# A change to a kernel

A Trainium2 kernel in raw Bass. Each change is traced through the code before it is run; then its result is given, and at the end why.

## The inputs

From the reference program:

~~~python
kernel_name = 'mk_cond_resid_d4_seqx_r8_2f5918'
~~~

The reference program's inputs, by name, type and shape:

~~~text
x: float32 [32, 32, 256]
itok_Bx257_0_4111: int32 [32, 257]
itok_B_37_3939: int32 [32]
itok_B_1_198: int32 [32]
itok_B_0_7: int32 [32]
fside_8xS_0: float32 [8, 32]
L0_cond_Wq: float32 [256, 256]
L0_cond_Wk: float32 [128, 256]
L0_cond_Wv: float32 [128, 256]
L0_cond_Wo: float32 [256, 256]
L0_cond_q_norm_scale: float32 [32]
L0_cond_k_norm_scale: float32 [32]
L0_cond_k_blocks: float32 [4112, 4, 16, 32]
L0_cond_v_blocks: float32 [4112, 4, 16, 32]
L1_cond_weights: float32 [200, 32, 32]
L2_cond_weights: float32 [8, 32, 32]
L3_cond_Wg: float32 [256, 1024]
L3_cond_Wu: float32 [256, 1024]
L3_cond_Wd: float32 [1024, 256]
L3_cond_Ag: float32 [8, 256, 16]
L3_cond_Bg: float32 [8, 16, 1024]
L3_cond_Au: float32 [8, 256, 16]
L3_cond_Bu: float32 [8, 16, 1024]
L3_cond_Ad: float32 [8, 1024, 16]
L3_cond_Bd: float32 [8, 16, 256]
~~~

## The kernel

This version passes the check below. Parts that the changes do not touch are left out, as marked.

~~~python
from contextlib import ExitStack
import concourse.bass as bass
import numpy as np
from concourse import mybir
F32 = mybir.dt.float32
F16 = mybir.dt.float16
F32R = mybir.dt.float32r
I32 = mybir.dt.int32
ALU = mybir.AluOpType
ACT = mybir.ActivationFunctionType
AX = mybir.AxisListType
P = 128
B, T, D = 32, 32, 256
H, G, HD = 8, 4, 32
GS = H // G
HALF = HD // 2
BLOCK, WINDOW = 16, 128
NBLK = 257
CACHE_BLOCKS = 16 * NBLK
GB = P // T
NG = B // GB
NPAIR = NG // 2
KD = D // P
SPAN = WINDOW + T
SLOTS = 12
BT = 8
NT = B // BT
BP = BT * SLOTS
BACK = WINDOW // BLOCK
WS = 3
NW = B * WS
KV = 2 * G * HD
BELEMS = G * BLOCK * HD
OLD_ROWS = B * SLOTS * BLOCK
NEW_ROWS = B * T
TILE_ROWS = BP * BLOCK
FF = 1024
NF = FF // P
NR = 128
RANK = 16
SCALE = 256.0 ** -0.5
EPS = 1e-6
THETA = 10000.0
BIG = 2.0 ** 100
TWO_PI = 2.0 * np.pi
PI_PARTS = (6.28125, 0.0019350051879882812, 3.019915981956753e-07)
MAGIC = 1.5 * 2.0 ** 23
PAIR_TOK = 2 * P
JOB = 4 * G * HD
def layout(fields):
    at, where = 0, {}
    for name, n in fields:
        where[name] = (at, at + n)
        at += n
    return where, at
# ... lines 56 to 63 left out
    def put(arr, where, name, v):
        lo, hi = where[name]
        arr[:, lo:hi] = v
# ... lines 67 to 94 left out
    put(c, C32, "wrt_b", s == np.arange(NW)[None, :] // WS)
    put(c, C32, "of_len", np.concatenate([s // GB == np.arange(NG)[None, :], s // BT == np.arange(NT)[None, :],
                                          np.ones((B, 1)), np.eye(B)], axis=1))
    g = np.arange(GB * NG)[None, :]
    put(c, C32, "group", s == (g % NG) * GB + g // NG)
    return a, b, c
FFN_PIECES = (["lora"] + [f"{k}{f}" for f in range(NF) for k in ("gate", "up")]
              + ["down00", "down01", "down10", "down11", "down_lora", "tail"])
STAGES = ["kt", "scores", "pt", "pv", "wo", "mix1", "mix2", "xt"]
LOOP_ORDER = (
    ["lora", "gate0", "up0", "gate1", "up1", ("kt", 0), "gate2", ("scores", 0), "up2", "gate3", "up3", "gate4",
     ("pt", 0), "up4", "gate5", ("pv", 0), "up5", ("wo", 0), "gate6", ("mix1", 0), "up6", ("mix2", 0), "gate7",
     ("xt", 0), ("kt", 1), "up7", ("scores", 1), "down00", "down01", "down10", ("pt", 1), "down11",
     ("pv", 1), "down_lora", ("wo", 1), ("mix1", 1), "tail", ("mix2", 1), ("xt", 1)])
START_ORDER = (
    [("kt", 0), ("kt", 1), ("move", 2), ("load", 3), ("scores", 0), ("scores", 1), ("winner", 1), ("split", "a"),
     ("pt", 0), ("pt", 1), ("winner", 2), ("move", 3), ("split", "gu0"), ("winner", 3), ("rows", 1),
     ("pv", 0), ("pv", 1), ("split", "gu1"), ("wo", 0), ("wo", 1), ("split", "b"), ("mix1", 0), ("mix1", 1),
     ("mix2", 0), ("mix2", 1), ("xt", 0), ("xt", 1)])
FIRST_ORDER = (
    [("use", "a"), "lora", ("use", "b"), ("use", "gu0"), "gate0", "up0", "gate1", "up1", ("split", "ad"), ("place", 1),
     "gate2", "up2", ("split", "d"), ("split", "bd"), "gate3", "up3", ("use", "gu1"), "gate4", "up4", ("kt", 0),
     "gate5", ("scores", 0), "up5", "gate6", "up6", ("pt", 0), "gate7", ("pv", 0), "up7", ("wo", 0), ("use", "d"),
     "down00", ("mix1", 0), "down01", ("mix2", 0), "down10", ("xt", 0), ("kt", 1), "down11", ("scores", 1),
     ("use", "ad"), "down_lora", ("pt", 1), ("use", "bd"), "tail", ("pv", 1), ("wo", 1), ("mix1", 1), ("mix2", 1),
     ("xt", 1)])
SPLITS = {"a": "pool", "gu0": "dve", "gu1": "dve", "b": "pool", "ad": "pool", "d": "pool", "bd": "pool"}
JOBS = [("k", 0), ("k", 4), ("q", 0), ("q", 2), ("q", 4), ("q", 6)]
POOL_JOBS = 3
def build(nc, x, table, lens, cond, subj, side, Wq, Wk, Wv, Wo, qs, ks, kb, vb, w1, w2,
          Wg, Wu, Wd, Ag, Bg, Au, Bu, Ad, Bd, c128, c96, c32, out):
    ctx = ExitStack()
    with ctx:
        def sb(name, shape, dt=F32):
            return ctx.enter_context(nc.sbuf_tensor(name, shape, dt))
        def share(*layers):
            sizes, made = [], []
            for layer in layers:
                with ExitStack() as inner:
                    made.append([inner.enter_context(nc.sbuf_tensor(name, shape, dt)) for name, shape, dt in layer])
                sizes.append(sum(-(-int(np.prod(shape[1:])) * (2 if dt == F16 else 4) // 32) * 8
                                 for _, shape, dt in layer))
            sb(f"place_of_{layers[0][0][0]}", [P, max(sizes)])
            return made
        def sem(name):
            return ctx.enter_context(nc.semaphore(name))
        kv_rows = nc.dram_tensor("kv_rows", (OLD_ROWS + NEW_ROWS, KV), F32, kind="Internal").ap()
        row_table = nc.dram_tensor("row_table", (B, SLOTS * BLOCK), F32, kind="Internal").ap()
        mix_rows = nc.dram_tensor("mix_rows", (2, B, T * T), F32, kind="Internal").ap()
# ... lines 144 to 148 left out
        def c1(name):
            return k128[:, C128[name][0]:C128[name][1]]
        def c9(name):
            return k96[:, C96[name][0]:C96[name][1]]
        def c3(name):
            return k32[:, C32[name][0]:C32[name][1]]
# ... lines 155 to 181 left out
        WEIGHTS = {"a": (a_raw[:, :], a_high[:, :], a_low[:, :]), "b": (b_raw[:, :], b_high[:, :], b_low[:, :]),
# ... lines 183 to 202 left out
        adapt = sb("adapt", [NR, B])
# ... lines 204 to 235 left out
        winner = sb("winner", [BP, NT * BLOCK])
        won = sb("won", [BP, NT * BLOCK])
        rows = sb("rows", [BP, NT * BLOCK])
# ... lines 239 to 248 left out
        R = range(2)
# ... lines 250 to 252 left out
        k_t = [sb(f"k_t{r}", [P, GB, SPAN]) for r in R]
# ... lines 254 to 268 left out
        x3_t = sb("x3_t", [P, KD, 2, P])
        xf_high = sb("xf_high", [P, KD * PAIR_TOK], F32R)
        xf_low = sb("xf_low", [P, KD * PAIR_TOK], F32R)
# ... lines 272 to 281 left out
        bank = [ctx.enter_context(nc.psum_tensor(f"bank{n}", [P, 512], F32)) for n in range(8)]
# ... lines 283 to 345 left out
        kt_psum = sem("kt_psum")
        far_kt_ready = sem("far_kt_ready")
        near_kt_ready = sem("near_kt_ready")
# ... lines 349 to 369 left out
        x3t_ready = sem("x3t_ready")
        xfhigh_ready = sem("xfhigh_ready")
        xf_ready = sem("xf_ready")
# ... lines 373 to 383 left out
        lowdraw_ready = sem("lowdraw_ready")
        lowdhigh_ready = sem("lowdhigh_ready")
        lowd_ready = sem("lowd_ready")
        down_psum = sem("down_psum")
        y_ready = sem("y_ready")
        y_out = sem("y_out")
        def over(ap, axis, n):
            ap = ap.unsqueeze(axis)
            shape = list(ap.shape)
            shape[axis] = n
            return ap.broadcast_to(shape)
        LOW_BANKS, HIGH_BANKS = bank[0:4], bank[4:8]
        FFN_BANKS = bank[4:8]
        SCORE = slice(0, 2 * SPAN)
        block = ctx.enter_context(nc.Block())
        def blocks_of(table, t0, t1):
            v = table.rearrange("(t b) (j o) -> (b j) t o", t=NT, o=BLOCK)[:, t0:t1, :]
            return v.rearrange("p t o -> p (t o)") if t1 - t0 == 1 else v
        def blocks_of_rows(t0, t1):
            v = rows[:, t0 * BLOCK:t1 * BLOCK]
            return v if t1 - t0 == 1 else v.rearrange("p (t o) -> p t o", o=BLOCK)
        @block.sync
        def _(sp):
# ... lines 407 to 419 left out
            def new_rows(i):
                sp.wait_ge(vk_ready, 2 * i + 2)
                sp.wait_ge(job_done, i + 1)
                lo = TILE_ROWS + 4 * i * P
                sp.dma_start(kv_rows[lo:lo + 4 * P, :].rearrange("(g p) c -> p g c", p=P),
                             new_kv[:, 4 * i:4 * i + 4, :]).then_inc(new_out, 16)
            def block_rows(t):
                sp.wait_ge(k_moved, t + 1)
                sp.wait_ge(v_moved, t + 1)
                lo = t * TILE_ROWS + (NEW_ROWS if t else 0)
                sp.dma_start(kv_rows[lo:lo + TILE_ROWS, :].rearrange("(p o) c -> p (o c)", o=BLOCK),
                             kv_blk[:, :, :].rearrange("p o c -> p (o c)")).then_inc(blk_out, 16)
            def rows_out_to_table(t0, t1):
                sp.wait_ge(rows_ready, 1 if t0 == 0 else 2)
                sp.dma_start(blocks_of(row_table, t0, t1), blocks_of_rows(t0, t1)).then_inc(rows_out, 16)
            def rows_back(t1):
                sp.wait_ge(rows_out, 16 if t1 == 1 else 32)
                sp.dma_start(row_b[0:t1 * BT, :], row_table[0:t1 * BT, :]).then_inc(rows_in, 16)
            block_rows(0)
# ... lines 439 to 443 left out
            sp.wait_ge(kv_in[1], 16 * (GB + 1))
            for a, src in enumerate((Ag, Au)):
                for k in range(KD):
                    at = (a * KD + k) * NR
                    sp.dma_start(a_raw[:, at:at + NR].rearrange("p (n r) -> p n r", r=RANK),
                                 src[:, k * P:(k + 1) * P, :].rearrange("n p r -> p n r")).then_inc(w_in["a"], 16)
            sp.wait_ge(job_done, len(JOBS))
            sp.wait_ge(q_ready, NT)
            sp.wait_ge(qt_psum, NT)
            for a, src in enumerate((Bg, Bu)):
                sp.dma_start(b_raw[:, a * FF:(a + 1) * FF], src.rearrange("n r f -> (n r) f")).then_inc(w_in["b"], 16)
            block_rows(2)
            for a, src in enumerate((Wg, Wu)):
                sp.dma_start(gu_raw[:, a * KD:(a + 1) * KD, :], src.rearrange("(k p) f -> p k f", p=P)
                             ).then_inc(w_in["gu"], 16)
            block_rows(3)
            rows_out_to_table(1, NT)
            sp.dma_start(d_raw[:, :].rearrange("p (k d) -> p k d", k=NF), Wd.rearrange("(k p) f -> p k f", p=P)
                         ).then_inc(w_in["d"], 16)
            rows_back(NT)
            for k in range(NF):
                sp.dma_start(ad_raw[:, k * NR:(k + 1) * NR].rearrange("p (n r) -> p n r", r=RANK),
                             Ad[:, k * P:(k + 1) * P, :].rearrange("n p r -> p n r")).then_inc(w_in["ad"], 16)
            sp.dma_start(bd_raw[:, :], Bd.rearrange("n r f -> (n r) f")).then_inc(w_in["bd"], 16)
            def store(m):
                for r in R:
                    sp.wait_ge(y_ready, 2 * m + r + 1)
                    sp.dma_start(out[bass.ds(m * 2 * GB + GB * r, GB), :, :].rearrange("s t d -> (s t) d"),
                                 xs[:, bass.ds(2 * m + r, 1), :].rearrange("p a d -> p (a d)")).then_inc(y_out, 16)
# ... lines 473 to 475 left out
        SPLIT_AT = {name: n + 1 for n, name in enumerate(SPLITS)}
        LOADS = {"a": 2 * KD, "b": 2, "gu0": 2, "gu1": 2, "ad": NF, "d": 1, "bd": 1}
        def take_low(eng, name):
            eng.wait_ge(high_ready, SPLIT_AT[name])
            raw, high, low = WEIGHTS[name]
            eng.tensor_tensor(low, raw, high.bitcast(F32), ALU.subtract).then_inc(split_ready[name], 1)
        @block.gpsimd
        def _(pool):
# ... lines 484 to 491 left out
            def load_blocks(t):
                for dst, src, seen, done in ((k_raw, kb, k_moved, k_in), (v_raw, vb, v_moved, v_in)):
                    if t:
                        pool.wait_ge(seen, t)
                    pool.indirect_dma_start(dst[:, :], None, src.rearrange("n g o d -> n (g o d)"),
                                            bass.IndirectOffsetOnAxis(ap=blk_i[:, t:t + 1], axis=0)).then_inc(done, 16)
# ... lines 498 to 521 left out
            load_blocks(1)
            def prepare(n, r, pair):
                table_rows = kv_rows if pair is not None else kv_rows[0:TILE_ROWS + NEW_ROWS, :]
                if pair is not None:
                    pool.wait_ge(kv_in[r], pair * (GB + 1) * 16)
                pool.tensor_copy(idx[r][:, 0:GB], far_i[:, bass.ds(GB * n, GB)]).then_inc(idx_ready, 1)
                pool.tensor_copy(idx[r][:, GB:GB + 1], near_i[:, bass.ds(n, 1)]).then_inc(idx_ready, 1)
# ... lines 529 to 539 left out
            def spread_q(n, r):
                for h in range(GS):
                    src = q_t[:, bass.ds(n, 1), h, :].rearrange("p a (s t) -> p (a s) t", s=GB)
                    pool.tensor_tensor(q_bd[r][:, :, :, h, :], over(src, 2, 2),
                                       over(over(c1("pair"), 1, GB), 3, T), ALU.mult).then_inc(qbd_ready, 1)
            def spread_w(n, r):
                for w in range(2):
                    src = mix_w[:, w, bass.ds(n, 1), :].rearrange("p a d -> p (a d)")
                    pool.tensor_tensor(w_mix[r][:, w, :, :], over(src, 1, GB), over(c1("sample"), 2, T),
                                       ALU.mult).then_inc(wmix_ready, 1)
# ... lines 550 to 560 left out
            def keep(n, r):
                pool.wait_ge(x3_ready, n + 1)
                pool.tensor_copy(xs[:, bass.ds(n, 1), :].rearrange("p a d -> p (a d)"), x3[r][:, :]).then_inc(x3_kept, 1)
# ... lines 564 to 602 left out
        def _(act):
# ... lines 604 to 615 left out
            def square(j):
                kind, g = JOBS[j]
                ng, src = (4, k_in_f) if kind == "k" else (2, q_in_f)
                if j:
                    act.wait_ge(ssum_ready, j)
                if kind == "q":
                    act.wait_ge(q_ready, g // 2 + 1)
                act.activation(sq[:, :], src[:, g:g + ng, :].rearrange("p t c -> p (t c)"), ACT.Square
                               ).then_inc(sq_ready, 1)
            def root(j):
                act.wait_ge(meansq_ready, j + 1)
                act.activation(rms[:, :], meansq[:, :], ACT.Sqrt).then_inc(rms_ready, 1)
            def take_q(i):
                act.wait_ge(q_psum, i + 1)
                act.copy(q_in_f[:, 2 * i:2 * i + 2, :].rearrange("p t c -> p (t c)"), bank[(5, 6, 1, 2)[i]][:, :]
                         ).then_inc(q_ready, 1)
            def move_k(t):
                act.wait_ge(k_in, 16 * (t + 1))
                if t:
                    act.wait_ge(blk_out, 16 * t)
                act.copy(kv_blk[:, :, 0:G * HD].rearrange("p o (g d) -> p o g d", d=HD),
                         k_raw[:, :].rearrange("p (g o d) -> p o g d", g=G, d=HD)).then_inc(k_moved, 1)
            def take_qt(i):
                act.wait_ge(qt_psum, i + 1)
                act.copy(q_t[:, 2 * i:2 * i + 2, :, :].rearrange("p g h t -> p (g h t)"), bank[3 + i % 2][:, :]
                         ).then_inc(qt_ready, 1)
            def take_vk(i):
                act.wait_ge(vk_psum, i + 1)
                src = bank[1 + i][:, :].rearrange("p (t c) -> p t c", t=2)
                act.copy(new_kv[:, 2 * i:2 * i + 2, G * HD:KV], src[:, :, 0:G * HD])
                act.copy(k_in_f[:, 2 * i:2 * i + 2, :], src[:, :, G * HD:KV]).then_inc(vk_ready, 1)
            take_vk(0)
            take_vk(1)
# ... lines 649 to 684 left out
            def attention(stage, n, r, b, pair):
                first = isinstance(pair, int) and pair == 0
                if stage == "kt":
                    act.wait_ge(kt_psum, n + 1)
                    act.copy(k_t[r][:, :, 0:P], b[0][:, :].rearrange("p (s i) -> p s i", s=GB)).then_inc(far_kt_ready, 1)
                elif stage == "scores":
                    for half in range(2):
                        act.wait_ge(ntop_ready, 2 * n + half + 1)
                        for j in range(4 * half, 4 * half + 4):
                            v = prob[r][:, j // 2, j % 2, :]
                            last = act.activation(v, v, ACT.Exp, bias=ntop[r][:, j:j + 1], scale=SCALE,
                                                  accum_out=den[r][:, j:j + 1])
                        last.then_inc(exp_ready, 1)
                elif stage == "pt":
                    act.wait_ge(pfar_psum, 2 * n + 1)
                    act.copy(p_far[r][:, 0:2, :].rearrange("p s c -> p (s c)"), b[2][:, :]).then_inc(pfar0_ready, 1)
                elif stage == "pv":
                    act.wait_ge(o_psum, n + 1)
                    act.copy(o_t[r][:, :, :, :].rearrange("p h s t -> p s h t"),
                             b[1][:, 0:2 * P].rearrange("p (s h t) -> p s h t", s=GB, h=GS)).then_inc(o_ready, 1)
                elif stage == "xt":
                    act.wait_ge(x3t_psum, n + 1)
                    act.copy(x3_t[:, :, r, :], b[0][:, 0:2 * P].rearrange("p (k t) -> p k t", k=KD)
                             ).then_inc(x3t_ready, 1)
            def take_high(name):
                act.wait_ge(w_in[name[0:2] if name in ("gu0", "gu1") else name], 16 * LOADS[name])
                if name in ("gu0", "gu1"):
                    act.wait_ge(v_moved, NT)
                    act.wait_ge(k_moved, NT)
                if name in ("b", "d"):
                    act.wait_ge(blk_out, 16 * NT)
                act.copy(WEIGHTS[name][1], WEIGHTS[name][0]).then_inc(high_ready, 1)
            def h_high_part(m, f):
                act.wait_ge(hf_ready, NF * m + f + 1)
                act.copy(h_high[:, f, :], hf[f % 2][:, :]).then_inc(hhigh_ready, 1)
            def ffn(piece, m):
                if piece == "lora":
                    act.wait_ge(x3t_ready, 2 * m + 2)
                    act.copy(xf_high[:, :], x3_t[:, :, :, :].rearrange("p k r t -> p (k r t)")
                             ).then_inc(xfhigh_ready, 1)
                elif piece == "up0":
                    act.wait_ge(lowraw_ready, m + 1)
                    act.copy(low_high[:, :], low_raw[:, :]).then_inc(lowhigh_ready, 1)
                if piece.startswith("up"):
                    f = int(piece[2:])
                    act.wait_ge(gu_psum, NF * m + f + 1)
                    act.activation(th[f % 3][:, :], FFN_BANKS[f % 3][:, 0:PAIR_TOK], ACT.Tanh,
                                   scale=0.5).then_inc(tanh_ready, 1)
                    if f:
                        h_high_part(m, f - 1)
                elif piece == "down00":
                    h_high_part(m, NF - 1)
                elif piece == "down_lora":
                    act.wait_ge(lowdraw_ready, m + 1)
                    act.copy(lowd_high[:, :], lowd_raw[:, :]).then_inc(lowdhigh_ready, 1)
            def steps(order, m, pair):
                first_pair = order is START_ORDER
                for step in order:
                    if isinstance(step, str):
                        ffn(step, m)
                    elif step[0] == "split":
                        take_high(step[1])
                    elif step[0] == "move":
                        move_k(step[1])
                    elif step[0] in STAGES:
                        stage, r = step
                        attention(stage, 2 * m + 2 + r, r, HIGH_BANKS if first_pair and r else LOW_BANKS, pair)
# ... lines 752 to 758 left out
        def _(dve):
            count = [0]
            def then(ins):
                count[0] += 1
                ins.then_inc(vector_order, 1)
                dve.wait_ge(vector_order, count[0])
# ... lines 765 to 799 left out
            dve.wait_ge(w_psum, 2)
            dve.tensor_copy(w_vkq[:, :, KV:], bank[6][:, :].rearrange("p (k c) -> p k c", k=KD)).then_inc(w_ready, 1)
            def writers():
                then(dve.tensor_copy(wr_i[:, :], len_all[0:BP, NG + NT:NG + NT + 1]))
# ... lines 804 to 812 left out
            def writer_blocks():
                dve.wait_ge(blk_in, 16 * NT)
                then(dve.tensor_copy(blk_f[:, :], blk_i[:, :]))
                dve.tensor_tensor(wid_sel[:, :, :], over(c9("writer"), 1, NT), over(blk_f[:, :], 2, BT * WS),
                                  ALU.mult).then_inc(widsel_ready, 1)
            def take_w_o():
                dve.wait_ge(w_psum, 3)
                dve.tensor_copy(w_o[:, :, :].rearrange("p h d -> p (h d)"), bank[7][:, :]).then_inc(w_ready, 1)
            def small_tables():
                then(dve.tensor_scalar(thresh[:, :], len_all[:, 16:16 + B], -BIG, BIG * WINDOW, ALU.mult, ALU.add))
                then(dve.tensor_scalar(adapt[:, :], len_all[:, 48:48 + B], c1("adapter"), None, ALU.is_equal))
                for k in range(4):
                    then(dve.tensor_scalar(bits_i[:, k:k + 1], len_i[:, :], k, 1, ALU.logical_shift_right,
                                           ALU.bitwise_and))
                then(dve.tensor_copy(bits[:, :], bits_i[:, :]))
            def move_v(t):
                dve.wait_ge(v_in, 16 * (t + 1))
                if t:
                    dve.wait_ge(blk_out, 16 * t)
                dve.tensor_copy(kv_blk[:, :, G * HD:KV].rearrange("p o (g d) -> p o g d", d=HD),
                                v_raw[:, :].rearrange("p (g o d) -> p o g d", g=G, d=HD)).then_inc(v_moved, 1)
            def norm_rope(j):
                kind, g = JOBS[j]
                n, nh, ng, src = (0, G, 4, k_in_f) if kind == "k" else (1, H, 2, q_in_f)
                dve.wait_ge(sq_ready, j + 1)
                dve.tensor_reduce(ssum[:, :], sq[:, :].rearrange("p (a d) -> p a d", d=HD), AX.X, ALU.add
                                  ).then_inc(ssum_ready, 1)
                dve.wait_ge(ssum_ready, j + 1)
                dve.tensor_scalar(meansq[:, :], ssum[:, :], 1.0 / HD, EPS, ALU.mult, ALU.add).then_inc(meansq_ready, 1)
                if kind == "k":
                    dve.wait_ge(vk_ready, g // 2 + 2)
                else:
                    dve.wait_ge(q_ready, g // 2 + 1)
                x4 = src[:, g:g + ng, :].rearrange("p t (h d) -> p t h d", d=HD)
                s4 = sin_x[:, :].rearrange("p (t h d) -> p t h d", t=ng, d=HD)
                for a in range(2):
                    mine, other = slice(a * HALF, (a + 1) * HALF), slice((1 - a) * HALF, (2 - a) * HALF)
                    then(dve.tensor_tensor(s4[:, :, :, mine], x4[:, :, :, other],
                                           over(rope_s[:, n, g:g + ng, mine], 2, nh), ALU.mult))
                if j < POOL_JOBS:
                    dve.wait_ge(cos_ready, j + 1)
                else:
                    then(dve.tensor_tensor(cos_x[:, :].rearrange("p (t h d) -> p t h d", t=ng, d=HD), x4,
                                           over(rope_c[:, n, g:g + ng, :], 2, nh), ALU.mult))
                then(dve.tensor_tensor(sin_x[:, :], sin_x[:, :], cos_x[:, :], ALU.add))
                dve.wait_ge(rms_ready, j + 1)
                then(dve.reciprocal(rstd[:, :], rms[:, :]))
                r4 = rstd[:, :].rearrange("p (t h) -> p t h", t=ng)
                if kind == "k":
                    last = dve.tensor_tensor(new_kv[:, g:g + 4, 0:G * HD].rearrange("p t (h d) -> p t h d", d=HD),
                                             s4, over(r4, 3, HD), ALU.mult)
                else:
                    if g:
                        dve.wait_ge(qt_psum, g // 2)
                    for h in range(GS):
                        last = dve.tensor_tensor(q_rot[:, :, h, :].rearrange("p t (g d) -> p t g d", d=HD),
                                                 sin_x[:, :].rearrange("p (t g h d) -> p t g h d", t=2, h=GS, d=HD)
                                                 [:, :, :, h, :],
                                                 over(r4.rearrange("p t (g h) -> p t g h", h=GS)[:, :, :, h], 3, HD),
                                                 ALU.mult)
                last.then_inc(job_done, 1)
                dve.wait_ge(job_done, j + 1)
            def find_winners(t):
                then(dve.tensor_scalar(same[:, :], wid_all[:, :], blk_f[:, t:t + 1], None, ALU.is_equal))
                then(dve.tensor_tensor(cand[:, :, :], wr_all[:, :, :], over(same[:, :], 1, BLOCK), ALU.mult))
                then(dve.tensor_reduce(winner[:, t * BLOCK:(t + 1) * BLOCK], cand[:, :, :], AX.X, ALU.max))
            def number_rows(t0, t1):
                c = slice(t0 * BLOCK, t1 * BLOCK)
                own = c9("own")[:, c]
                then(dve.tensor_scalar(won[:, c], winner[:, c], 0.0, None, ALU.is_gt))
                then(dve.scalar_tensor_tensor(winner[:, c], winner[:, c], float(TILE_ROWS - 1), own, ALU.add,
                                              ALU.subtract))
                then(dve.tensor_tensor(winner[:, c], winner[:, c], won[:, c], ALU.mult))
                dve.tensor_tensor(rows[:, c], winner[:, c], own, ALU.add).then_inc(rows_ready, 1)
            def shift_rows(ns):
                width = SLOTS * BLOCK
                for k in (3, 2, 1, 0):
                    width -= 1 << k
                    then(dve.tensor_tensor(row_d[0:ns, 0:width], row_b[0:ns, 1 << k:width + (1 << k)],
                                           row_b[0:ns, 0:width], ALU.subtract))
                    last = dve.scalar_tensor_tensor(row_b[0:ns, 0:width], row_d[0:ns, 0:width], bits[0:ns, k:k + 1],
                                                    row_b[0:ns, 0:width], ALU.mult, ALU.add)
                    if k:
                        then(last)
                last.then_inc(shift_ready, 1)
# ... lines 898 to 926 left out
            dve.tensor_copy(far_i[:, 0:BT], bank[0][:, 0:BT]).then_inc(place_ready, 1)
            dve.tensor_copy(near_i[:, 0:2], bank[0][:, B:B + 2]).then_inc(place_ready, 1)
            dve.tensor_copy(bias[:, :], bank[0][:, B + NG:B + 2 * NG]).then_inc(place_ready, 1)
            norm_rope(3)
            norm_rope(4)
            move_v(1)
            norm_rope(5)
            def row(ap, n):
                return ap[:, bass.ds(n, 1), :].rearrange("p a d -> p (a d)")
            def attention(stage, n, r, b, pair):
                first = isinstance(pair, int) and pair == 0
                if stage == "kt":
                    for s in range(GB):
                        last = dve.scalar_tensor_tensor(mask[r][:, s, :], c1("posbig"),
                                                        thresh[:, bass.ds(GB * n + s, 1)], c1("hide"),
                                                        ALU.subtract, ALU.min)
                    last.then_inc(mask_ready, 1)
                    dve.wait_ge(kt_psum, n + 1)
                    dve.tensor_copy(k_t[r][:, :, P:SPAN], b[1][:, 0:P].rearrange("p (s i) -> p s i", s=GB)
                                    ).then_inc(near_kt_ready, 1)
                elif stage == "scores":
                    dve.wait_ge(mask_ready, n + 1)
                    for half in range(2):
                        dve.wait_ge(scores_psum, 2 * n + half + 1)
                        dve.nop(nofuse=True)
                        for j in range(4 * half, 4 * half + 4):
                            s = (j // 2) % 2
                            last = dve.tensor_tensor_reduce(
                                prob[r][:, j // 2, j % 2, :], b[(2, 0)[half] + j % 2][:, s * SPAN:(s + 1) * SPAN],
                                mask[r][:, j // 2, :], 1.0, -3.0e38, ALU.add, ALU.max, top[r][:, j:j + 1])
                        last.then_inc(top_ready, 1)
                        dve.wait_ge(top_ready, 2 * n + half + 1)
                        q = slice(4 * half, 4 * half + 4)
                        dve.tensor_scalar(ntop[r][:, q], top[r][:, q], -SCALE, None, ALU.mult).then_inc(ntop_ready, 1)
                    for half in range(2):
                        dve.wait_ge(exp_ready, 2 * n + half + 1)
                        q = slice(4 * half, 4 * half + 4)
                        dve.reciprocal(rden[r][:, q], den[r][:, q]).then_inc(rden_ready, 1)
                elif stage == "pt":
                    dve.wait_ge(pfar_psum, 2 * n + 2)
                    dve.tensor_copy(p_far[r][:, 2:4, :].rearrange("p s c -> p (s c)"), b[3][:, :]
                                    ).then_inc(pfar1_ready, 1)
                    dve.wait_ge(pnear_psum, n + 1)
                    dve.tensor_tensor(p_near[r][:, :, :], over(b[0][:, 0:2 * P], 1, GB),
                                      over(c1("sample"), 2, 2 * P), ALU.mult).then_inc(pnear_ready, 1)
                elif stage == "wo":
                    dve.wait_ge(wo_psum, n + 1)
                    dve.tensor_tensor(x1[r][:, :], b[0][:, 0:D], row(xs, n), ALU.add).then_inc(x1_ready, 1)
                elif stage == "mix1":
                    dve.wait_ge(mix1_psum, n + 1)
                    dve.tensor_tensor(x2[r][:, :], b[2][:, 0:D], x1[r][:, :], ALU.add).then_inc(x2_ready, 1)
                elif stage == "mix2":
                    dve.wait_ge(mix2_psum, n + 1)
                    dve.wait_ge(x2_ready, n + 1)
                    if not first:
                        dve.wait_ge(x3_kept, n - 1)
                    dve.scalar_tensor_tensor(x3[r][:, :], b[3][:, 0:D], bias[:, bass.ds(n, 1)], x2[r][:, :],
                                             ALU.add, ALU.add).then_inc(x3_ready, 1)
            def h_low_part(m, f):
                dve.wait_ge(hhigh_ready, NF * m + f + 1)
                dve.tensor_tensor(h_low[:, f, :], hf[f % 2][:, :], h_high[:, f, :].bitcast(F32), ALU.subtract
                                  ).then_inc(h_ready, 1)
            def h_whole(m, f):
                b = FFN_BANKS[f % 3]
                at = NF * m + f + 1
                dve.wait_ge(tanh_ready, at)
                dve.scalar_tensor_tensor(gs[f % 2][:, :], th[f % 3][:, :], 1.0, b[:, 0:PAIR_TOK], ALU.add,
                                         ALU.mult).then_inc(gs_ready, 1)
                dve.wait_ge(gs_ready, at)
                dve.scalar_tensor_tensor(hf[f % 2][:, :], b[:, PAIR_TOK:], 0.5, gs[f % 2][:, :], ALU.mult,
                                         ALU.mult).then_inc(hf_ready, 1)
            def ffn(piece, m):
                if piece == "lora":
                    dve.wait_ge(xfhigh_ready, m + 1)
                    dve.tensor_tensor(xf_low[:, :], x3_t[:, :, :, :].rearrange("p k r t -> p (k r t)"),
                                      xf_high[:, :].bitcast(F32), ALU.subtract).then_inc(xf_ready, 1)
                    dve.wait_ge(low_psum, m + 1)
                    for a in range(2):
                        last = dve.tensor_tensor(
                            low_raw[:, a * PAIR_TOK:(a + 1) * PAIR_TOK].rearrange("p (s t) -> p s t", t=T),
                            FFN_BANKS[3][:, a * PAIR_TOK:(a + 1) * PAIR_TOK].rearrange("p (s t) -> p s t", t=T),
                            over(adapt[:, bass.ds(2 * GB * m, 2 * GB)], 2, T), ALU.mult)
                    last.then_inc(lowraw_ready, 1)
                if piece == "up0":
                    dve.wait_ge(lowhigh_ready, m + 1)
                    dve.tensor_tensor(low_low[:, :], low_raw[:, :], low_high[:, :].bitcast(F32), ALU.subtract
                                      ).then_inc(low_ready, 1)
                if piece.startswith("up"):
                    f = int(piece[2:])
                    h_whole(m, f)
                    if f:
                        h_low_part(m, f - 1)
                elif piece == "down00":
                    h_low_part(m, NF - 1)
                elif piece == "down_lora":
                    dve.wait_ge(lowd_psum, m + 1)
                    dve.tensor_tensor(lowd_raw[:, :].rearrange("p (s t) -> p s t", t=T),
                                      FFN_BANKS[0][:, 0:PAIR_TOK].rearrange("p (s t) -> p s t", t=T),
                                      over(adapt[:, bass.ds(2 * GB * m, 2 * GB)], 2, T), ALU.mult
                                      ).then_inc(lowdraw_ready, 1)
                    dve.wait_ge(lowdhigh_ready, m + 1)
                    dve.tensor_tensor(lowd_low[:, :], lowd_raw[:, :], lowd_high[:, :].bitcast(F32), ALU.subtract
                                      ).then_inc(lowd_ready, 1)
                elif piece == "tail":
                    for r in R:
                        dve.wait_ge(down_psum, 2 * m + r + 1)
                        dve.wait_ge(x3_kept, 2 * m + r + 1)
                        dve.tensor_tensor(row(xs, 2 * m + r), FFN_BANKS[3 - r][:, 0:D], row(xs, 2 * m + r), ALU.add
                                          ).then_inc(y_ready, 1)
            def steps(order, m, pair):
                first_pair = order is START_ORDER
                for step in order:
# ... lines 1039 to 1042 left out
                    elif step[0] == "rows":
                        number_rows(1, NT)
                    elif step[0] == "split" and SPLITS[step[1]] == "dve":
                        take_low(dve, step[1])
                    elif step[0] == "move":
                        move_v(step[1])
                    elif step[0] == "place":
                        dve.wait_ge(rows_in, 32)
                        shift_rows(B)
                        dve.wait_ge(place_psum, 2)
                        dve.tensor_copy(far_i[:, BT:B], bank[0][:, BT:B]).then_inc(place_ready, 1)
                        dve.tensor_copy(near_i[:, 2:NG], bank[0][:, B + 2:B + NG]).then_inc(place_ready, 1)
                    elif step[0] in STAGES:
                        stage, r = step
                        attention(stage, 2 * m + 2 + r, r, HIGH_BANKS if first_pair and r else LOW_BANKS, pair)
            steps(START_ORDER, -1, 0)
# ... lines 1059 to 1064 left out
        def _(pe):
# ... lines 1066 to 1088 left out
            def turn_w_o():
                pe.wait_ge(wo_in, 64)
                for h in range(GS):
                    for a in range(2):
                        last = pe.transpose(bank[7][:, h * D + a * P:h * D + (a + 1) * P], wo_raw[:, a, h, :], ident)
                last.then_inc(w_psum, 1)
            def project(i, dst, cols, done):
                for t in range(2):
                    for k in range(KD):
                        last = pe.matmul(bank[dst][:, t * D:(t + 1) * D], x_t[:, k, 2 * i + t, :], w_vkq[:, k, cols],
                                         start=(k == 0), stop=(k == KD - 1))
                last.then_inc(done, 1)
# ... lines 1101 to 1122 left out
            def turn_q(i):
                pe.wait_ge(job_done, 3 + i)
                if i >= 2:
                    pe.wait_ge(qt_ready, i - 1)
                for t in range(2):
                    for h in range(GS):
                        last = pe.transpose(bank[3 + i % 2][:, (t * GS + h) * P:(t * GS + h + 1) * P],
                                            q_rot[:, t, h, :], ident)
                last.then_inc(qt_psum, 1)
            def place(ns, with_bias):
                n = ns // GB
                pe.transpose(bank[0][:, 0:ns], row_b[0:ns, 0:P], ident[0:ns, 0:ns])
# ... lines 1135 to 1152 left out
            def attention(stage, n, r, b, pair):
                first = isinstance(pair, int) and pair == 0
                if stage == "kt":
                    pe.wait_ge(kv_in[r], (pair + 1) * (GB + 1) * 16)
                    if first:
                        pe.wait_ge(qt_ready, NT)
                    else:
                        pe.wait_ge(x3t_ready, n)
                    for s in range(GB):
                        pe.transpose(b[0][:, s * P:(s + 1) * P], far[r][:, s, 0:G * HD], ident)
                    pe.transpose(b[1][:, 0:P], near[r][:, 0:G * HD], ident).then_inc(kt_psum, 1)
                elif stage == "scores":
                    pe.wait_ge(far_kt_ready, n + 1)
                    pe.wait_ge(near_kt_ready, n + 1)
                    pe.wait_ge(qbd_ready, 2 * n + 2)
                    for half in range(2):
# ... lines 1169 to 1210 left out
                elif stage == "mix2":
                    pe.wait_ge(x2_ready, n + 1)
                    pe.matmul(b[3][:, 0:D], w_mix[r][:, 1, :, :].rearrange("p s d -> p (s d)"), x2[r][:, :],
                              start=True, stop=True).then_inc(mix2_psum, 1)
                elif stage == "xt":
                    pe.wait_ge(x3_ready, n + 1)
                    if not first:
                        pe.wait_ge(xf_ready, pair)
                    for k in range(KD):
                        last = pe.transpose(b[0][:, k * P:(k + 1) * P], x3[r][:, k * P:(k + 1) * P], ident)
                    last.then_inc(x3t_psum, 1)
            def product(dst, w, x, start, stop):
                for n, (a, b) in enumerate(((0, 0), (0, 1), (1, 0))):
                    last = pe.matmul(dst, w[a], x[b], start=start and n == 0, stop=stop and n == 2)
                return last
            def base_product(a, f):
                for k in range(KD):
                    product(FFN_BANKS[f % 3][:, a * PAIR_TOK:(a + 1) * PAIR_TOK],
                            [w[:, a, k, f * P:(f + 1) * P] for w in w_gu], [x[:, k, :] for x in m_xf], k == 0, False)
            def ffn(piece, m):
                if piece == "lora":
                    pe.wait_ge(xf_ready, m + 1)
                    for a in range(2):
                        for k in range(KD):
                            last = product(FFN_BANKS[3][:, a * PAIR_TOK:(a + 1) * PAIR_TOK],
                                           [w[:, a, k, :] for w in w_a], [x[:, k, :] for x in m_xf],
                                           k == 0, k == KD - 1)
                    last.then_inc(low_psum, 1)
                elif piece.startswith("gate") or piece.startswith("up"):
                    a = int(piece.startswith("up"))
                    f = int(piece[-1])
                    if piece == "gate0":
                        for n in range(3):
                            base_product(0, n)
                        pe.wait_ge(low_ready, m + 1)
                    elif a == 0 and f >= 3:
                        pe.wait_ge(hf_ready, NF * m + f - 2)
                        base_product(0, f)
                    elif a:
                        base_product(1, f)
                    last = product(FFN_BANKS[f % 3][:, a * PAIR_TOK:(a + 1) * PAIR_TOK],
                                   [w[:, a, f * P:(f + 1) * P] for w in w_b], [x[:, a, :] for x in m_low], False, True)
                    if a:
                        last.then_inc(gu_psum, 1)
                elif piece == "down_lora":
                    pe.wait_ge(h_ready, NF * m + NF)
                    for k in range(NF):
                        last = product(FFN_BANKS[0][:, 0:PAIR_TOK], [w[:, k, :] for w in w_ad],
                                       [x[:, k, :] for x in m_h], k == 0, k == NF - 1)
                    last.then_inc(lowd_psum, 1)
                elif piece == "tail":
                    for r in R:
                        for k in range(NF - 2, NF):
                            down(r, k)
                    pe.wait_ge(lowd_ready, m + 1)
                    for r in R:
                        product(FFN_BANKS[3 - r][:, 0:D], [x[:, r * P:(r + 1) * P] for x in m_lowd],
                                w_bd, False, True).then_inc(down_psum, 1)
                else:
                    r, third = int(piece[4]), int(piece[5])
                    if r == 0:
                        pe.wait_ge(h_ready, NF * m + 3 * third + 3)
                    for k in range(3 * third, 3 * third + 3):
                        down(r, k)
            def down(r, k):
                product(FFN_BANKS[3 - r][:, 0:D], [x[:, k, r * P:(r + 1) * P] for x in m_h],
                        [w[:, k, :] for w in w_d], k == 0, False)
            def steps(order, m, pair):
                first_pair = order is START_ORDER
                for step in order:
# ... lines 1281 to 1284 left out
                    elif step[0] == "place":
                        pe.wait_ge(shift_ready, 2)
                        pe.wait_ge(x3t_ready, 2)
                        place(B, False)
                        pe.wait_ge(place_ready, 5)
# ... lines 1290 to 1298 left out
NAMES = [("x", "x"), ("itok_Bx257_0_4111", "table"), ("itok_B_37_3939", "lens"), ("itok_B_1_198", "cond"),
# ... lines 1300 to 1304 left out
def kernel(**inputs):
# ... lines 1306 to 1309 left out
    def give(name, a):
        a = np.ascontiguousarray(a)
        arrays[f"in_{name}"] = a
        args[name] = nc.dram_tensor(f"in_{name}", a.shape, mybir.dt.from_np(a.dtype), kind="ExternalInput").ap()
# ... lines 1314 to 1317 left out
    args["out"] = nc.dram_tensor("out", (B, T, D), F32, kind="ExternalOutput").ap()
# ... lines 1319 to 1322 left out
~~~

## The check

Each version is built for the chip and then run in the instruction-level simulator with its race detector on. The run must end, and the outputs must be finite and agree with the reference within bounds. A version can fail by a data race, a semaphore race, a deadlock, NaN or inf, wrong values, a read of memory that it has not written, or a refusal by the build. The simulator fills memory that was never written with NaN and refuses most reads of bytes that still belong to an earlier tile.

## Change 1, to the kernel above

~~~diff
--- before.py
+++ after.py
@@ -98,27 +98,27 @@
     g = np.arange(GB * NG)[None, :]
     put(c, C32, "group", s == (g % NG) * GB + g // NG)
     return a, b, c
-FFN_PIECES = (["lora"] + [f"{k}{f}" for f in range(NF) for k in ("gate", "up")]
+FFN_PIECES = (["lora", "adapt"] + [f"{k}{f}" for f in range(NF) for k in ("gate", "up")]
               + ["down00", "down01", "down10", "down11", "down_lora", "tail"])
-STAGES = ["kt", "scores", "pt", "pv", "wo", "mix1", "mix2", "xt"]
+STAGES = ["kt", "scores", "pt", "pv", "wo", "mix1", "mix2", "xt", "xf"]
 LOOP_ORDER = (
-    ["lora", "gate0", "up0", "gate1", "up1", ("kt", 0), "gate2", ("scores", 0), "up2", "gate3", "up3", "gate4",
-     ("pt", 0), "up4", "gate5", ("pv", 0), "up5", ("wo", 0), "gate6", ("mix1", 0), "up6", ("mix2", 0), "gate7",
-     ("xt", 0), ("kt", 1), "up7", ("scores", 1), "down00", "down01", "down10", ("pt", 1), "down11",
-     ("pv", 1), "down_lora", ("wo", 1), ("mix1", 1), "tail", ("mix2", 1), ("xt", 1)])
+    ["lora", "adapt", "gate0", "up0", "gate1", "up1", ("kt", 0), "gate2", "up2", ("scores", 0), "gate3", "up3",
+     "gate4", "up4", ("pt", 0), "gate5", "up5", ("pv", 0), "gate6", ("wo", 0), "up6", ("mix1", 0),
+     "gate7", ("mix2", 0), "up7", ("xt", 0), ("kt", 1), ("xf", 0), "down00", ("scores", 1), "down01", "down10",
+     "down11", ("pt", 1), "down_lora", ("pv", 1), ("wo", 1), ("mix1", 1), ("mix2", 1), ("xt", 1), ("xf", 1), "tail"])
 START_ORDER = (
-    [("kt", 0), ("kt", 1), ("move", 2), ("load", 3), ("scores", 0), ("scores", 1), ("winner", 1), ("split", "a"),
-     ("pt", 0), ("pt", 1), ("winner", 2), ("move", 3), ("split", "gu0"), ("winner", 3), ("rows", 1),
-     ("pv", 0), ("pv", 1), ("split", "gu1"), ("wo", 0), ("wo", 1), ("split", "b"), ("mix1", 0), ("mix1", 1),
-     ("mix2", 0), ("mix2", 1), ("xt", 0), ("xt", 1)])
+    [("kt", 0), ("kt", 1), ("move", 2), ("load", 3), ("scores", 0), ("scores", 1), ("split", "a"),
+     ("pt", 0), ("pt", 1), ("move", 3), ("winner", 2), ("winner", 3), ("rows", 1), ("pv", 0), ("pv", 1), ("wo", 0),
+     ("wo", 1), ("split", "gu0"), ("mix1", 0), ("mix1", 1), ("split", "gu1"), ("mix2", 0), ("mix2", 1), ("split", "b"),
+     ("xt", 0), ("xt", 1), ("xf", 0), ("xf", 1)])
 FIRST_ORDER = (
-    [("use", "a"), "lora", ("use", "b"), ("use", "gu0"), "gate0", "up0", "gate1", "up1", ("split", "ad"), ("place", 1),
-     "gate2", "up2", ("split", "d"), ("split", "bd"), "gate3", "up3", ("use", "gu1"), "gate4", "up4", ("kt", 0),
-     "gate5", ("scores", 0), "up5", "gate6", "up6", ("pt", 0), "gate7", ("pv", 0), "up7", ("wo", 0), ("use", "d"),
-     "down00", ("mix1", 0), "down01", ("mix2", 0), "down10", ("xt", 0), ("kt", 1), "down11", ("scores", 1),
-     ("use", "ad"), "down_lora", ("pt", 1), ("use", "bd"), "tail", ("pv", 1), ("wo", 1), ("mix1", 1), ("mix2", 1),
-     ("xt", 1)])
-SPLITS = {"a": "pool", "gu0": "dve", "gu1": "dve", "b": "pool", "ad": "pool", "d": "pool", "bd": "pool"}
+    [("use", "a"), "lora", ("shift", 1), "adapt", ("place", 1), ("use", "b"), ("use", "gu0"), "gate0", "up0", "gate1",
+     "up1", "gate2", "up2", ("split", "ad"), "gate3", "up3", ("kt", 0), ("use", "gu1"), "gate4", ("scores", 0), "up4",
+     "gate5", ("split", "d"), "up5", ("pt", 0), "gate6", "up6", ("pv", 0), ("split", "bd"), ("wo", 0),
+     "gate7", ("mix1", 0), "up7", ("mix2", 0), ("use", "d"), "down00", ("xt", 0), ("kt", 1), ("xf", 0), "down01",
+     ("scores", 1), "down10", "down11", ("pt", 1), ("use", "ad"), "down_lora", ("pv", 1), ("wo", 1), ("mix1", 1), ("mix2", 1),
+     ("xt", 1), ("xf", 1), ("use", "bd"), "tail"])
+SPLITS = {"a": "pool", "gu0": "dve", "gu1": "pool", "b": "dve", "ad": "pool", "d": "dve", "bd": "pool"}
 JOBS = [("k", 0), ("k", 4), ("q", 0), ("q", 2), ("q", 4), ("q", 6)]
 POOL_JOBS = 3
 def build(nc, x, table, lens, cond, subj, side, Wq, Wk, Wv, Wo, qs, ks, kb, vb, w1, w2,
@@ -387,6 +387,8 @@
         down_psum = sem("down_psum")
         y_ready = sem("y_ready")
         y_out = sem("y_out")
+        def xf_half(t, r):
+            return t[:, :].rearrange("p (k t) -> p k t", k=KD)[:, :, r * P:(r + 1) * P]
         def over(ap, axis, n):
             ap = ap.unsqueeze(axis)
             shape = list(ap.shape)
@@ -447,12 +449,12 @@
                     at = (a * KD + k) * NR
                     sp.dma_start(a_raw[:, at:at + NR].rearrange("p (n r) -> p n r", r=RANK),
                                  src[:, k * P:(k + 1) * P, :].rearrange("n p r -> p n r")).then_inc(w_in["a"], 16)
+            block_rows(2)
             sp.wait_ge(job_done, len(JOBS))
             sp.wait_ge(q_ready, NT)
             sp.wait_ge(qt_psum, NT)
             for a, src in enumerate((Bg, Bu)):
                 sp.dma_start(b_raw[:, a * FF:(a + 1) * FF], src.rearrange("n r f -> (n r) f")).then_inc(w_in["b"], 16)
-            block_rows(2)
             for a, src in enumerate((Wg, Wu)):
                 sp.dma_start(gu_raw[:, a * KD:(a + 1) * KD, :], src.rearrange("(k p) f -> p k f", p=P)
                              ).then_inc(w_in["gu"], 16)
@@ -704,8 +706,13 @@
                              b[1][:, 0:2 * P].rearrange("p (s h t) -> p s h t", s=GB, h=GS)).then_inc(o_ready, 1)
                 elif stage == "xt":
                     act.wait_ge(x3t_psum, n + 1)
+                    if not first:
+                        act.wait_ge(xf_ready, n - 1)
                     act.copy(x3_t[:, :, r, :], b[0][:, 0:2 * P].rearrange("p (k t) -> p k t", k=KD)
                              ).then_inc(x3t_ready, 1)
+                elif stage == "xf":
+                    act.wait_ge(x3t_ready, n + 1)
+                    act.copy(xf_half(xf_high, r), x3_t[:, :, r, :]).then_inc(xfhigh_ready, 1)
             def take_high(name):
                 act.wait_ge(w_in[name[0:2] if name in ("gu0", "gu1") else name], 16 * LOADS[name])
                 if name in ("gu0", "gu1"):
@@ -718,11 +725,7 @@
                 act.wait_ge(hf_ready, NF * m + f + 1)
                 act.copy(h_high[:, f, :], hf[f % 2][:, :]).then_inc(hhigh_ready, 1)
             def ffn(piece, m):
-                if piece == "lora":
-                    act.wait_ge(x3t_ready, 2 * m + 2)
-                    act.copy(xf_high[:, :], x3_t[:, :, :, :].rearrange("p k r t -> p (k r t)")
-                             ).then_inc(xfhigh_ready, 1)
-                elif piece == "up0":
+                if piece == "up0":
                     act.wait_ge(lowraw_ready, m + 1)
                     act.copy(low_high[:, :], low_raw[:, :]).then_inc(lowhigh_ready, 1)
                 if piece.startswith("up"):
@@ -930,20 +933,21 @@
             norm_rope(3)
             norm_rope(4)
             move_v(1)
+            find_winners(1)
             norm_rope(5)
             def row(ap, n):
                 return ap[:, bass.ds(n, 1), :].rearrange("p a d -> p (a d)")
             def attention(stage, n, r, b, pair):
                 first = isinstance(pair, int) and pair == 0
                 if stage == "kt":
+                    dve.wait_ge(kt_psum, n + 1)
+                    dve.tensor_copy(k_t[r][:, :, P:SPAN], b[1][:, 0:P].rearrange("p (s i) -> p s i", s=GB)
+                                    ).then_inc(near_kt_ready, 1)
                     for s in range(GB):
                         last = dve.scalar_tensor_tensor(mask[r][:, s, :], c1("posbig"),
                                                         thresh[:, bass.ds(GB * n + s, 1)], c1("hide"),
                                                         ALU.subtract, ALU.min)
                     last.then_inc(mask_ready, 1)
-                    dve.wait_ge(kt_psum, n + 1)
-                    dve.tensor_copy(k_t[r][:, :, P:SPAN], b[1][:, 0:P].rearrange("p (s i) -> p s i", s=GB)
-                                    ).then_inc(near_kt_ready, 1)
                 elif stage == "scores":
                     dve.wait_ge(mask_ready, n + 1)
                     for half in range(2):
@@ -982,6 +986,10 @@
                         dve.wait_ge(x3_kept, n - 1)
                     dve.scalar_tensor_tensor(x3[r][:, :], b[3][:, 0:D], bias[:, bass.ds(n, 1)], x2[r][:, :],
                                              ALU.add, ALU.add).then_inc(x3_ready, 1)
+                elif stage == "xf":
+                    dve.wait_ge(xfhigh_ready, n + 1)
+                    dve.tensor_tensor(xf_half(xf_low, r), x3_t[:, :, r, :], xf_half(xf_high, r).bitcast(F32),
+                                      ALU.subtract).then_inc(xf_ready, 1)
             def h_low_part(m, f):
                 dve.wait_ge(hhigh_ready, NF * m + f + 1)
                 dve.tensor_tensor(h_low[:, f, :], hf[f % 2][:, :], h_high[:, f, :].bitcast(F32), ALU.subtract
@@ -996,10 +1004,7 @@
                 dve.scalar_tensor_tensor(hf[f % 2][:, :], b[:, PAIR_TOK:], 0.5, gs[f % 2][:, :], ALU.mult,
                                          ALU.mult).then_inc(hf_ready, 1)
             def ffn(piece, m):
-                if piece == "lora":
-                    dve.wait_ge(xfhigh_ready, m + 1)
-                    dve.tensor_tensor(xf_low[:, :], x3_t[:, :, :, :].rearrange("p k r t -> p (k r t)"),
-                                      xf_high[:, :].bitcast(F32), ALU.subtract).then_inc(xf_ready, 1)
+                if piece == "adapt":
                     dve.wait_ge(low_psum, m + 1)
                     for a in range(2):
                         last = dve.tensor_tensor(
@@ -1046,9 +1051,10 @@
                         take_low(dve, step[1])
                     elif step[0] == "move":
                         move_v(step[1])
-                    elif step[0] == "place":
+                    elif step[0] == "shift":
                         dve.wait_ge(rows_in, 32)
                         shift_rows(B)
+                    elif step[0] == "place":
                         dve.wait_ge(place_psum, 2)
                         dve.tensor_copy(far_i[:, BT:B], bank[0][:, BT:B]).then_inc(place_ready, 1)
                         dve.tensor_copy(near_i[:, 2:NG], bank[0][:, B + 2:B + NG]).then_inc(place_ready, 1)
@@ -1214,8 +1220,6 @@
                               start=True, stop=True).then_inc(mix2_psum, 1)
                 elif stage == "xt":
                     pe.wait_ge(x3_ready, n + 1)
-                    if not first:
-                        pe.wait_ge(xf_ready, pair)
                     for k in range(KD):
                         last = pe.transpose(b[0][:, k * P:(k + 1) * P], x3[r][:, k * P:(k + 1) * P], ident)
                     last.then_inc(x3t_psum, 1)
@@ -1229,7 +1233,9 @@
                             [w[:, a, k, f * P:(f + 1) * P] for w in w_gu], [x[:, k, :] for x in m_xf], k == 0, False)
             def ffn(piece, m):
                 if piece == "lora":
-                    pe.wait_ge(xf_ready, m + 1)
+                    pe.wait_ge(xf_ready, 2 * m + 2)
+                    if not (isinstance(m, int) and m == 0):
+                        pe.wait_ge(y_ready, 2 * m - 1)
                     for a in range(2):
                         for k in range(KD):
                             last = product(FFN_BANKS[3][:, a * PAIR_TOK:(a + 1) * PAIR_TOK],
@@ -1241,6 +1247,8 @@
                     f = int(piece[-1])
                     if piece == "gate0":
                         for n in range(3):
+                            if n == 2 and not (isinstance(m, int) and m == 0):
+                                pe.wait_ge(y_ready, 2 * m)
                             base_product(0, n)
                         pe.wait_ge(low_ready, m + 1)
                     elif a == 0 and f >= 3:
@@ -1266,7 +1274,7 @@
                     for r in R:
                         product(FFN_BANKS[3 - r][:, 0:D], [x[:, r * P:(r + 1) * P] for x in m_lowd],
                                 w_bd, False, True).then_inc(down_psum, 1)
-                else:
+                elif piece.startswith("down"):
                     r, third = int(piece[4]), int(piece[5])
                     if r == 0:
                         pe.wait_ge(h_ready, NF * m + 3 * third + 3)
~~~

### Trace

1. The hunks, in order.
 - Order lists: "adapt" follows "lora"; a stage "xf" is added; "tail" moves behind ("xf", 1); ("shift", 1) is parted from ("place", 1). `SPLITS` gives gu1 to pool, and b and d to dve.
 - `xf_half`: a [P, KD, P] view of `xf_high` or `xf_low`.
 - sync: `block_rows(2)` moves ahead of the b loads.
 - act: "xt" gains `xf_ready >= n - 1`; "xf" copies one half of `xf_high`; the whole-tile copy in "lora" goes.
 - dve: `find_winners(1)` moves ahead of `norm_rope(5)`; in "kt" the near copy precedes the masks; "xf" writes half of `xf_low`; the low product is read in "adapt"; shift and place are separate branches.
 - pe: "xt" loses `xf_ready >= pair`; "lora" waits `xf_ready >= 2m+2` and `y_ready >= 2m-1`; "gate0" waits `y_ready >= 2m` before n = 2; the final branch tests for "down".

2. Shape of the new views. `x3_t` is [P, 2, 2, 128]. The old flattening "p (k r t)" puts (k, r, t) at 256k + 128r + t. `xf_half` splits 512 columns into k = 2 by 256 and takes `r * P:(r + 1) * P`, the same addresses. Both operands are [128, 2, 128] in SBUF, read and written by ACT and DVE; the F32R bitcast keeps 4 bytes.

3. Counts of the new stage. n = 2m + 2 + r, so START (m = -1) gives n = 0, 1; FIRST gives 2, 3; a loop trip with m = 1 gives 4, 5. Each n adds one to `x3t_ready`, `xfhigh_ready` and `xf_ready`, and DVE waits `xfhigh_ready, n + 1`. PE lora at m = 0 wants 2, at m = 1 wants 4, at m = 3 wants 8: exactly both halves of pair m.

4. Can ACT overwrite `xf_high` while PE still reads pair m? The half for n = 2m+2 is written after ACT's `x3t_psum >= n + 1`. In LOOP_ORDER ("xt", 0) stands after "up7", and in FIRST_ORDER after "up7" and "down00". The last readers of xf are the gate and up products; the Trainium skill states that matmuls start and complete in program order, so the transpose's increment follows those reads. DVE's write of `xf_low` comes through `xfhigh_ready` after that.

5. The wait removed from PE "xt". Which hazard did it cover? It kept ACT from overwriting `x3_t` before DVE had subtracted. ACT now holds `xf_ready >= n - 1` itself: for n = 2 that is 1, the subtract of n = 0; for n = 5 it is 4, the subtract of n = 3. That wait also covers DVE's read of `xf_high`. For bank 0, the earlier reader in "wo" precedes `x1_ready`, x2 and x3 in DVE's chain; PE waits `x3_ready, n + 1`. The next "kt" waits `x3t_ready, n` after ACT's bank-0 read.

6. "tail" now follows "xf", so `xf_ready` no longer implies that tail m-1 has been evacuated. Tail reads `FFN_BANKS[3 - r]`: r = 0 is bank 7, r = 1 is bank 6. Lora writes bank 7; with m = 1 it waits `y_ready >= 1`, the r = 0 add. `base_product(0, n)` writes banks 4, 5, 6 for n = 0, 1, 2; before n = 2 it waits `y_ready >= 2`. At m = 3 the values are 5 and 6, of eight in all.
 Banks 4 and 5 need their own check. Bank 4 was read by DVE in "down_lora", before `lowd_ready`, which PE's tail awaited. Bank 5 last held f = 7, read by `h_whole`, ahead of the h_ready count of 8 which "down_lora" awaited. For m = 0 the high banks of START were drained earlier: bank 7 by x3 of n = 1, bank 6 by x2, bank 5 by `o_t`, bank 4 by ACT's `x3_t` copy, all before `xf_ready` 2.

7. Does the later tail expose other buffers? Tail reads h_high and h_low for k = 6, 7 and lowd. Pair m+1 writes h only after a gu_psum from PE behind tail, and lowd only after a later lowd_psum. The xs rows: tail waits `x3_kept, 2m + r + 1`, and `keep` for the next pair writes other rows. The waits on y_ready cannot close a loop: DVE's tail needs down_psum and x3_kept, neither of which depends on the next lora.

8. The first pass, as a deadlock walk. PE: lora, then place, which waits `shift_ready, 2`. DVE: shift (`rows_in >= 32`), adapt (low_psum from lora), place (place_psum). ACT's up0 waits lowraw_ready from adapt. The row table comes from `rows` in START through SP, with no step behind FIRST. PE then waits place_ready 5, before the gates; DVE's place has no need of a gate. "adapt" on PE falls through since the last branch now requires "down"; on DVE it is the first branch and on ACT it matches nothing. `FFN_PIECES` also carries it.

9. A loop trip. PE gate3 wants hf_ready of f = 0, issued by DVE in up0, well before. DVE "scores" 0 stands after up2 on every printed engine. DVE "mix2" stands between gate7 and up7 on PE and DVE alike. ACT's down00 needs hf of up7, and DVE's h_low of f = 7 needs ACT's copy; both precede "xt". At "xf" DVE waits for ACT's copy, which waits for PE's transpose, placed before tail. Tail then runs. No backward edge appears.

10. Splits. `SPLITS` keeps its key order, so `SPLIT_AT` stays a1, gu0 2, gu1 3, b 4, ad 5, d 6, bd 7. ACT takes a, gu0, gu1, b in START and ad, d, bd in FIRST: same numbers. Each "use" still precedes its reader: b before gate0, gu1 before gate4, d before down00, bd before tail. DVE's d waits high_ready 6, ACT's copy at the same position, whose load waits rows_ready 2 from START. Shared SBUF layers are left out; visible guards such as v_moved, k_moved and blk_out on ACT, and job_done, q_ready and qt_psum on SP, reach whichever engine takes the low part through high_ready. Ordering that rested on DVE's own program order for gu1 cannot be read here.

11. `block_rows(2)` earlier: it waits k_moved 3 and v_moved 3, from START's move 2. That follows "kt", which needs kv_in and qt_ready, neither from a later SP line. gu_raw still issues after it, and move 3 still waits blk_out 48.

12. `find_winners(1)` earlier: blk_f and the writer tables already serve t = 0 unseen; the writes go to columns 16:32 of `winner`, while `number_rows(0, 1)` would touch 0:16. `number_rows(1, NT)` still follows winners 2 and 3.

13. The "kt" swap on DVE: near columns of `k_t[r]` were read by PE's scores of n - 2, ahead of kt_psum in PE order. `scores` still waits `mask_ready, n + 1`.

14. Left-out parts of steps, attention, place and prepare hide pool's handling of the new step names; no verdict rests on them. The riskiest new access is lora's write to bank 7 beside DVE's tail read, closed by `pe.wait_ge(y_ready, 2 * m - 1)`, with `2 * m` for bank 6. No printed line fails, so a pass is forecast, with residual doubt over shared buffers behind the swapped splits.

Verdict before the run: it passes the check (chance of passing: 77 in 100).

### Result

The version passed the check.

## Why change 1 passed

A near version deadlocked:

~~~text
DeadlockException: Deadlock detected!
simulate(): machine quiescent with 70 timeline(s) still parked — deadlock:
  core 0 I-1400: parked on SemWait { wait: SyncWait { sync_type: semaphore, id: 175, ant_name: Some("kt_psum"), wait_mode: sem_ge_imm, wait_value: Some(4), wait_reg: None }, receive_overhead_ns: 7 }
  core 0 I-2302: parked on SemWait { wait: SyncWait { sync_type: semaphore, id: 199, ant_name: Some("x3t_ready"), wait_mode: sem_ge_imm, wait_value: Some(3), wait_reg: None }, receive_overhead_ns: 29 }
[cut]
~~~

From that version to this one:

~~~diff
--- before.py
+++ after.py
@@ -104,7 +104,7 @@
 LOOP_ORDER = (
     ["lora", "adapt", "gate0", "up0", "gate1", "up1", ("kt", 0), "gate2", "up2", ("scores", 0), "gate3", "up3",
-     "gate4", "up4", ("pt", 0), "gate5", "up5", ("pv", 0), "gate6", ("wo", 0), "up6", ("kt", 1), ("mix1", 0),
-     "gate7", ("mix2", 0), "up7", ("xt", 0), ("scores", 1), "down00", ("xf", 0), "down01", "down10", "down11",
-     ("pt", 1), "down_lora", ("pv", 1), ("wo", 1), ("mix1", 1), ("mix2", 1), ("xt", 1), ("xf", 1), "tail"])
+     "gate4", "up4", ("pt", 0), "gate5", "up5", ("pv", 0), "gate6", ("wo", 0), "up6", ("mix1", 0),
+     "gate7", ("mix2", 0), "up7", ("xt", 0), ("kt", 1), ("xf", 0), "down00", ("scores", 1), "down01", "down10",
+     "down11", ("pt", 1), "down_lora", ("pv", 1), ("wo", 1), ("mix1", 1), ("mix2", 1), ("xt", 1), ("xf", 1), "tail"])
 START_ORDER = (
     [("kt", 0), ("kt", 1), ("move", 2), ("load", 3), ("scores", 0), ("scores", 1), ("split", "a"),
@@ -115,7 +115,7 @@
     [("use", "a"), "lora", ("shift", 1), "adapt", ("place", 1), ("use", "b"), ("use", "gu0"), "gate0", "up0", "gate1",
      "up1", "gate2", "up2", ("split", "ad"), "gate3", "up3", ("kt", 0), ("use", "gu1"), "gate4", ("scores", 0), "up4",
-     "gate5", ("split", "d"), "up5", ("pt", 0), "gate6", "up6", ("pv", 0), ("kt", 1), ("split", "bd"), ("wo", 0),
-     "gate7", ("mix1", 0), "up7", ("mix2", 0), ("scores", 1), ("use", "d"), "down00", ("xt", 0), ("xf", 0), "down01",
-     "down10", "down11", ("pt", 1), ("use", "ad"), "down_lora", ("pv", 1), ("wo", 1), ("mix1", 1), ("mix2", 1),
+     "gate5", ("split", "d"), "up5", ("pt", 0), "gate6", "up6", ("pv", 0), ("split", "bd"), ("wo", 0),
+     "gate7", ("mix1", 0), "up7", ("mix2", 0), ("use", "d"), "down00", ("xt", 0), ("kt", 1), ("xf", 0), "down01",
+     ("scores", 1), "down10", "down11", ("pt", 1), ("use", "ad"), "down_lora", ("pv", 1), ("wo", 1), ("mix1", 1), ("mix2", 1),
      ("xt", 1), ("xf", 1), ("use", "bd"), "tail"])
 SPLITS = {"a": "pool", "gu0": "dve", "gu1": "pool", "b": "dve", "ad": "pool", "d": "dve", "bd": "pool"}
~~~

It holds because both `LOOP_ORDER` and `FIRST_ORDER` put `("xt", 0), ("kt", 1)` in that order. On PE, stage "kt" runs `pe.wait_ge(x3t_ready, n)` when it is not in the first pair. For r = 1 at m = 0, n = 3, so three `x3t_ready` increments are needed. The third comes from ACT's "xt" copy for n = 2, which waits `x3t_psum, n + 1`. PE supplies that in its own ("xt", 0).

The near version's `FIRST_ORDER` put ("kt", 1) after ("pv", 0), well before ("xt", 0). PE would then stop at its wait before issuing the transposes that feed it.

The message fits: a wait for `x3t_ready` 3, likely PE's kt for n = 3, and a wait for `kt_psum` 4 (n + 1), in ACT's or DVE's kt. ACT's ("xf", 0) also waits 3, but ACT meets the `kt_psum` 4 wait first. The message names no engines.

The near `LOOP_ORDER` had the same inversion; the printed waits stop the run earlier, so that one is not run. The rule comes from the code: each engine's steps follow the list, so a wait must not stand before the same engine's step that leads to its increment.

On a chip. No chip run of this version is shown, and a pass in the simulator leaves that open.

The trace in hindsight. The forecast was right, but no step tested the riskiest order. Step 5 quotes the deciding wait, "The next "kt" waits `x3t_ready, n`", only as protection of bank 0; it never sets ("kt", 1) against ("xt", 0). Step 9 closes with "No backward edge appears" without that pair.

Step 9 is false in "both precede "xt"" for its loop trip: `LOOP_ORDER` has up7, ("xt", 0), ("kt", 1), ("xf", 0), then "down00", so only up7 precedes ("xt", 0). Only `FIRST_ORDER` has "down00" ahead of it. No wait is broken by this.

Step 14's choice, bank 7 beside tail, was not the near failure. Steps 10, 12 and 14 lean on left-out lines; the pass settles their doubts on shared buffers and pool's step names in the simulator only.

To carry over. When stages are reordered in a list that several engines walk, check each wait on a semaphore against the same engine's step that starts the chain to that increment: here ("kt", 1) waits on `x3t_ready`, which needs PE's own ("xt", 0) first.
